# Start-up reordering: input loads moved from the ACT queue to the SP and Pool queues, ternary-weight buffers re-aliased, and the W2 split deferred

A Trainium2 kernel in raw Bass, reviewed for correctness before it was run.

## The reference

~~~python
import numpy as np
import jax
import jax.numpy as jnp
def _softmax(x, axis=-1):
    return jax.nn.softmax(x, axis=axis)
def _gelu(x):
    return jax.nn.gelu(x, approximate=True)
def _silu(x):
    return jax.nn.silu(x)
def _sigmoid(x):
    return jax.nn.sigmoid(x)
def _layernorm(x, axis=-1, eps=1e-05):
    m = jnp.mean(x, axis=axis, keepdims=True)
    v = jnp.var(x, axis=axis, keepdims=True)
    return (x - m) / jnp.sqrt(v + eps)
def _scatter_add(tgt, idx, src, axis=0):
    return tgt.at[idx].add(src)
def _segment_sum(src, seg, n):
    return jax.ops.segment_sum(src, seg, n)
kernel_name = 'mk_prb_d1_jaxref_r4_a7c8ca'
def setup_inputs(seed: int=0):
    np.random.seed(seed)
    _w = jnp.asarray
    def _L0_attn_setup():
        import jax, jax.numpy as jnp
        import numpy as np
        B, T, D_IN, D_PROJ, D_OUT, MEM = (8, 512, 256, 256, 256, 40)
        def _fsmn_memory(p, memory_weights):
            M = memory_weights.shape[0] - 1
            b, t, d = p.shape
            rhs = memory_weights[1:][::-1].T[:, None, :]
            lhs = jnp.pad(p.transpose(0, 2, 1), ((0, 0), (0, 0), (M - 1, 0)))
            band = jax.lax.conv_general_dilated(lhs, rhs, window_strides=(1,), padding='VALID', feature_group_count=d, dimension_numbers=('NCH', 'OIH', 'NCH')).transpose(0, 2, 1)
            cs = jnp.cumsum(p, axis=1)
            band_sum = cs - jnp.pad(cs, ((0, 0), (M, 0), (0, 0)))[:, :t]
            total = cs[:, -1:]
            return band + memory_weights[0] * (total - band_sum)
        key = jax.random.key(seed)
        k1, k2, k3, k4 = jax.random.split(key, 4)
        x = jax.random.normal(k1, (B, T, D_IN), dtype=jnp.float32)
        lim1 = np.sqrt(6.0 / (D_IN + D_PROJ))
        lim2 = np.sqrt(6.0 / (D_PROJ + D_OUT))
        limm = np.sqrt(6.0 / (MEM + 1 + D_PROJ))
        W1 = jax.random.uniform(k2, (D_IN, D_PROJ), minval=-lim1, maxval=lim1, dtype=jnp.float32)
        W2 = jax.random.uniform(k3, (D_PROJ, D_OUT), minval=-lim2, maxval=lim2, dtype=jnp.float32)
        mw = jax.random.uniform(k4, (MEM + 1, D_PROJ), minval=-limm, maxval=limm, dtype=jnp.float32)
        mw = mw.at[0].set(0.0)
        bias1 = jnp.ones((D_PROJ,), dtype=jnp.float32)
        bias2 = jnp.ones((D_OUT,), dtype=jnp.float32)
        return {'input_data': x, 'W1': W1, 'bias1': bias1, 'W2': W2, 'bias2': bias2, 'memory_weights': mw}
    _L0_attn_in = _L0_attn_setup()
    def _L0_ffn_setup():
        import jax, jax.numpy as jnp
        import numpy as np
        THRESH_FACTOR = 0.7
        def ternary_quantize(w):
            delta = THRESH_FACTOR * jnp.mean(jnp.abs(w))
            return jnp.where(w > delta, 1.0, jnp.where(w < -delta, -1.0, 0.0)).astype(w.dtype)
        key = jax.random.key(seed)
        k1, k2, k3 = jax.random.split(key, 3)
        B, S, D_IN, D_OUT = (8, 1024, 256, 256)
        inp = {'input': jax.random.normal(k1, (B, S, D_IN), dtype=jnp.float32), 'weight': jax.random.normal(k2, (D_OUT, D_IN), dtype=jnp.float32) * (1.0 / np.sqrt(D_IN)), 'alpha': jnp.ones((1,), dtype=jnp.float32), 'bias': jax.random.normal(k3, (D_OUT,), dtype=jnp.float32) * (1.0 / np.sqrt(D_IN))}
        return inp
    _L0_ffn_in = _L0_ffn_setup()
    _d = {'L0_attn_input_data': _L0_attn_in['input_data'], 'L0_attn_W1': _L0_attn_in['W1'], 'L0_attn_bias1': _L0_attn_in['bias1'], 'L0_attn_W2': _L0_attn_in['W2'], 'L0_attn_bias2': _L0_attn_in['bias2'], 'L0_attn_memory_weights': _L0_attn_in['memory_weights'], 'L0_ffn_weight': _L0_ffn_in['weight'], 'L0_ffn_alpha': _L0_ffn_in['alpha'], 'L0_ffn_bias': _L0_ffn_in['bias']}
    _x0 = _d['L0_attn_input_data']
    _d['L0_attn_input_data'] = jax.random.normal(jax.random.fold_in(jax.random.key(seed), 1), (2, 2048, 256), dtype=_x0.dtype)
    del _x0
    return _d
def reference(L0_attn_input_data, L0_attn_W1, L0_attn_bias1, L0_attn_W2, L0_attn_bias2, L0_attn_memory_weights, L0_ffn_weight, L0_ffn_alpha, L0_ffn_bias):
    def _L0_attn_ref(input_data, W1, bias1, W2, bias2, memory_weights):
        import jax, jax.numpy as jnp
        import numpy as np
        B, T, D_IN, D_PROJ, D_OUT, MEM = (8, 512, 256, 256, 256, 40)
        def _fsmn_memory(p, memory_weights):
            M = memory_weights.shape[0] - 1
            b, t, d = p.shape
            rhs = memory_weights[1:][::-1].T[:, None, :]
            lhs = jnp.pad(p.transpose(0, 2, 1), ((0, 0), (0, 0), (M - 1, 0)))
            band = jax.lax.conv_general_dilated(lhs, rhs, window_strides=(1,), padding='VALID', feature_group_count=d, dimension_numbers=('NCH', 'OIH', 'NCH')).transpose(0, 2, 1)
            cs = jnp.cumsum(p, axis=1)
            band_sum = cs - jnp.pad(cs, ((0, 0), (M, 0), (0, 0)))[:, :t]
            total = cs[:, -1:]
            return band + memory_weights[0] * (total - band_sum)
        p = jnp.matmul(input_data, W1) + bias1
        p = _fsmn_memory(p, memory_weights)
        return jnp.matmul(p, W2) + bias2
    def _L0_ffn_ref(input, weight, alpha, bias):
        import jax, jax.numpy as jnp
        import numpy as np
        THRESH_FACTOR = 0.7
        def ternary_quantize(w):
            delta = THRESH_FACTOR * jnp.mean(jnp.abs(w))
            return jnp.where(w > delta, 1.0, jnp.where(w < -delta, -1.0, 0.0)).astype(w.dtype)
        w_ternary = ternary_quantize(weight)
        w_eff = w_ternary * alpha
        out = jnp.einsum('bsd,od->bso', input, w_eff) + bias
        return out
    x = L0_attn_input_data
    xn = _layernorm(x, axis=-1)
    x = x + _L0_attn_ref(xn, L0_attn_W1, L0_attn_bias1, L0_attn_W2, L0_attn_bias2, L0_attn_memory_weights) + _L0_ffn_ref(xn, L0_ffn_weight, L0_ffn_alpha, L0_ffn_bias)
    return x
_drawn_inputs = setup_inputs
def setup_inputs(seed=0):
    import zlib
    import numpy as np
    out = dict(_drawn_inputs(seed))
    spreads = {'L0_attn_bias1': (1.0, 0.6), 'L0_attn_bias2': (1.0, 0.6)}
    factors = {'L0_ffn_bias': 8.0}
    for name, (base, spread) in spreads.items():
        noise = np.random.default_rng([zlib.crc32(name.encode()), seed]).standard_normal(out[name].shape)
        drawn = base * np.exp(spread * noise) if base else spread * noise
        out[name] = jnp.asarray(drawn.astype(out[name].dtype))
    for name, factor in factors.items():
        out[name] = (out[name] * factor).astype(out[name].dtype)
    return out
~~~

## The kernel before

This version passed the check below.

~~~python
import concourse.bass as bass
from concourse import mybir
from contextlib import ExitStack
def fsmn_ternary_layer(nc, x_in, W1_in, b1_in, W2_in, b2_in, mw_in, w_in, alpha_in, bias_in,
                       ident_in, tapsum_in, out):
    f32 = mybir.dt.float32
    f32r = mybir.dt.float32r
    ALU = mybir.AluOpType
    ACT = mybir.ActivationFunctionType
    AX = mybir.AxisListType
    B, S, D = x_in.shape
    TAPS = mw_in.shape[0] - 1
    P = 128
    KH = D // P
    TILES = B * S // P
    CH = 4
    N = CH * P
    CHUNKS = TILES // CH
    CPB = CHUNKS // B
    L = 32
    Q = P // L
    NB = S // L
    LAGS = (TAPS + L - 2) // L + 1
    LEAD = LAGS - 1
    G = KH * L
    GS = 4
    SLOTS = 4
    USES = G // GS // SLOTS
    EARLY = 2
    RUN = LAGS * L
    WROW = P
    assert L - 1 + RUN <= WROW
    C_TAPS, C_TAIL, C_SUM, C_MW0, C_B1, C_ALL = 0, TAPS, 2 * TAPS, 2 * TAPS + 1, 2 * TAPS + 2, 2 * TAPS + 3
    EPS = 1e-5
    THRESH = 0.7 / (D * D)
    x_dram = x_in.rearrange("b (t p) c -> p (b t) c", p=P)
    out_dram = out.rearrange("b (t p) c -> p (b t) c", p=P)
    taps_dram = nc.dram_tensor("padded_taps", [Q, G, WROW], f32, kind="Internal")
    ctx = ExitStack()
    with ctx:
        def sb(name, shape, dt=f32):
            return ctx.enter_context(nc.sbuf_tensor(name, shape, dt))
        def sem(name):
            return ctx.enter_context(nc.semaphore(name))
        x = sb("x", [P, TILES, D])
        p = sb("p", [P, G, B, LEAD + NB])
        runs = sb("runs", [P, G, RUN])
        T = [sb(f"T{s}", [P, GS, LAGS, Q, L]) for s in range(SLOTS)]
        y = sb("y", [P, G, B * NB])
        yT0 = p[:, 0:L, :, :].rearrange("p g b n -> p (g b n)")[:, 0:B * S]
        yT1 = [sb(f"yT1_{j}", [P, N]) for j in range(2)]
        xn = [sb(f"xn{j}", [P, CH, D]) for j in range(2)]
        hi = [[sb(f"hi{j}{h}", [P, N], f32r) for h in range(KH)] for j in range(2)]
        lo = [[sb(f"lo{j}{h}", [P, N], f32r) for h in range(KH)] for j in range(2)]
        ffn = [sb(f"ffn{u}", [P, 2 * D]) for u in range(2)]
        stats = [sb(f"stats{j}", [P, CH, 6]) for j in range(2)]
        meanvar = [sb(f"meanvar{j}", [P, CH, 2]) for j in range(2)]
        var = [sb(f"var{j}", [P, CH]) for j in range(2)]
        std = [sb(f"std{j}", [P, CH]) for j in range(2)]
        rinv = [sb(f"rinv{j}", [P, CH]) for j in range(2)]
        newt = [sb(f"newt{j}", [P, CH]) for j in range(2)]
        newt2 = [sb(f"newt2{j}", [P, CH]) for j in range(2)]
        rstd = [sb(f"rstd{j}", [P, CH]) for j in range(2)]
        shift = [sb(f"shift{j}", [P, CH]) for j in range(2)]
        ident = sb("ident", [P, P])
        ones = sb("ones", [P, P])
        tapsum = sb("tapsum", [TAPS + 2, C_ALL])
        mw = sb("mw", [TAPS + 2, D])
        W1 = sb("W1", [P, KH, D])
        W2 = sb("W2", [P, KH, D])
        W1h, W1l = sb("W1h", [P, KH, D], f32r), sb("W1l", [P, KH, D], f32r)
        W2h, W2l = sb("W2h", [P, KH, D], f32r), sb("W2l", [P, KH, D], f32r)
        w = xn[1][:, 0:KH, :]
        tern = xn[1][:, KH:2 * KH, :]
        wneg = yT1[0][:, :].rearrange("p (h d) -> p h d", h=KH)
        wabs = sb("wabs", [P, 1])
        warm = sb("warm", [P, 1])
        wT = sb("wT", [P, KH, D], f32r)
        delta = sb("delta", [P, 2])
        alpha = sb("alpha", [P, 1])
        biases = sb("biases", [P, 2, D])
        taps = sb("taps", [P, KH, C_ALL])
        wpad = sb("wpad", [P, KH, WROW])
        xsums = sb("xsums", [P, KH, CHUNKS])
        xsum = sb("xsum", [P, KH, B])
        total = sb("total", [P, KH, B])
        b1sum = sb("b1sum", [P, KH])
        const = sb("const", [P, KH, B])
        constT = sb("constT", [P, KH, B, P])
        tail = sb("tail", [P, KH, TAPS])
        biasrow = sb("biasrow", [P, D])
        rows = sb("rows", [P, B, D])
        edge = sb("edge", [TAPS, D])
        def bank(name):
            return ctx.enter_context(nc.psum_tensor(name, [P, N], f32))
        xT_ps = [bank(f"xT_ps{h}") for h in range(KH)]
        pT_ps = [bank(f"pT_ps{h}") for h in range(KH)]
        o_ps = [bank(f"o_ps{u}") for u in range(2)]
        y_ps = [bank(f"y_ps{u}") for u in range(2)]
        x_loaded = [sem(f"x_loaded{k}") for k in range(CHUNKS)]
        W1_loaded, ident_loaded, mw_loaded = sem("W1_loaded"), sem("ident_loaded"), sem("mw_loaded")
        w_loaded, W2_loaded, small_loaded = sem("w_loaded"), sem("W2_loaded"), sem("small_loaded")
        zeroed = sem("zeroed")
        taps_mm, taps_done, wpad_done, taps_stored = sem("taps_mm"), sem("taps_done"), sem("wpad_done"), sem("taps_stored")
        wabs_done, wsum_mm, delta_done, ndelta_done = sem("wabs_done"), sem("wsum_mm"), sem("delta_done"), sem("ndelta_done")
        wneg_done, tern_done, wT_mm, wT_done = sem("wneg_done"), sem("tern_done"), sem("wT_mm"), sem("wT_done")
        W1h_done, W1l_done, W2h_done, W2l_done = sem("W1h_done"), sem("W1l_done"), sem("W2h_done"), sem("W2l_done")
        runs_loaded = sem("runs_loaded")
        T_built = [sem(f"T_built{s}") for s in range(SLOTS)]
        stats_done, agg_done, var_done, std_done = sem("stats_done"), sem("agg_done"), sem("var_done"), sem("std_done")
        rinv_done, newt_done, newt2_done, rstd_done = sem("rinv_done"), sem("newt_done"), sem("newt2_done"), sem("rstd_done")
        shift_done, xn_done = sem("shift_done"), sem("xn_done")
        xT_mm = [sem(f"xT_mm{h}") for h in range(KH)]
        hi_done = [sem(f"hi_done{h}") for h in range(KH)]
        lo_done = [sem(f"lo_done{h}") for h in range(KH)]
        pT_mm = [sem(f"pT_mm{h}") for h in range(KH)]
        p_done = [sem(f"p_done{h}") for h in range(KH)]
        o_mm = [sem(f"o_mm{u}") for u in range(2)]
        o_taken = [sem(f"o_taken{u}") for u in range(2)]
        ffn_added = [sem(f"ffn_added{u}") for u in range(2)]
        xsum_done, total_mm, const_a, const_done = sem("xsum_done"), sem("total_mm"), sem("const_a"), sem("const_done")
        constT_done, tail_done, rows_mm, edge_mm = sem("constT_done"), sem("tail_done"), sem("rows_mm"), sem("edge_mm")
        biasrow_done, rows_done, edge_done, rows_added, edge_added = (
            sem("biasrow_done"), sem("rows_done"), sem("edge_done"), sem("rows_added"), sem("edge_added"))
        y_mm = [sem(f"y_mm{u}") for u in range(2)]
        y_done = [sem(f"y_done{u}") for u in range(2)]
        yT0_done, yT1_done = sem("yT0_done"), sem("yT1_done")
        yhi_done = [sem(f"yhi_done{h}") for h in range(KH)]
        ylo_done = [sem(f"ylo_done{h}") for h in range(KH)]
        out_done = [sem(f"out_done{u}") for u in range(2)]
        out_stored = sem("out_stored")
        ds = bass.ds
        chunk_tiles = lambda k, first=0, count=CH: ds(k * CH + first, count)
        block = ctx.enter_context(nc.Block())
        def build_T(engine, s, q, use):
            rows_q = slice(q * L, (q + 1) * L)
            engine.tensor_copy(T[s][rows_q, :, :, q, :],
                               runs[rows_q, ds(use * (SLOTS * GS) + s * GS, GS), :].rearrange("p g (l j) -> p g l j", j=L)
                               ).then_inc(T_built[s], 1)
        @block.sync
        def _(sp):
            for k in range(CHUNKS):
                sp.dma_start(x[:, k * CH:(k + 1) * CH, :], x_dram[:, k * CH:(k + 1) * CH, :]).then_inc(x_loaded[k], 16)
                if k == 0:
                    sp.dma_start(W1[:, :, :], W1_in.rearrange("(h p) c -> p h c", p=P)).then_inc(W1_loaded, 16)
            with sp.Fori(0, CHUNKS) as k:
                for u in range(2):
                    sp.wait_ge(out_done[u], k + 1)
                    sp.dma_start(out_dram[:, chunk_tiles(k, 2 * u, 2), :], x[:, chunk_tiles(k, 2 * u, 2), :]
                                 ).then_inc(out_stored, 16)
            sp.wait_ge(out_stored, 16 * 2 * CHUNKS)
        @block.gpsimd
        def _(pool):
            nc.gpsimd.memset(ones[:, :], 1.0).then_inc(zeroed, 1)
            nc.gpsimd.memset(wpad[:, :, :], 0.0).then_inc(zeroed, 1)
            for s in range(SLOTS):
                nc.gpsimd.memset(T[s][:, :, :, :, :], 0.0).then_inc(zeroed, 1)
            nc.gpsimd.memset(p[:, :, :, 0:LEAD], 0.0).then_inc(zeroed, 1)
            pool.wait_ge(small_loaded, 16 * 3)
            nc.gpsimd.tensor_tensor(biasrow[:, :], biases[:, 0, :], biases[:, 1, :], ALU.add).then_inc(biasrow_done, 1)
            builds = [(s, q) for s in range(EARLY) for q in range(Q)]
            assert len(builds) <= 2 * (CHUNKS - 1)
            def first_builds(some):
                for s, q in some:
                    if q:
                        pool.wait_ge(T_built[s], q)
                    elif s:
                        pool.wait_ge(T_built[s - 1], Q)
                    build_T(nc.gpsimd, s, q, 0)
                if some:
                    s, q = some[-1]
                    pool.wait_ge(T_built[s], q + 1)
            for k in range(CHUNKS):
                if k == 1:
                    pool.wait_ge(runs_loaded, 16 * Q)
                    pool.wait_ge(zeroed, 3 + SLOTS)
                    pool.wait_ge(biasrow_done, 1)
                if k:
                    pool.wait_ge(ffn_added[1], k)
                    first_builds(builds[(k - 1) * 2:k * 2])
                for u in range(2):
                    pool.wait_ge(o_taken[u], k + 1)
                    at = x[:, chunk_tiles(k, 2 * u, 2), :]
                    nc.gpsimd.tensor_tensor(at, at, ffn[u][:, :].rearrange("p (t c) -> p t c", t=2),
                                            ALU.add).then_inc(ffn_added[u], 1)
            pool.wait_ge(ffn_added[1], CHUNKS)
            pool.wait_ge(rows_done, 1)
            for b in range(B):
                with pool.Fori(0, 2 * CPB) as k:
                    at = x[:, ds(k * 2 + b * (2 * 2 * CPB), 2), :]
                    pool.wait_ge(ffn_added[1], CHUNKS)
                    nc.gpsimd.tensor_tensor(at, at, rows[:, b:b + 1, :].to_broadcast([P, 2, D]),
                                            ALU.add).then_inc(rows_added, 1)
            pool.wait_ge(edge_done, 1)
            pool.wait_ge(rows_added, 2 * CHUNKS)
            for b in range(B):
                at = x[0:TAPS, b * CPB * CH, :]
                if b:
                    pool.wait_ge(edge_added, b)
                nc.gpsimd.tensor_tensor(at, at, edge[:, :], ALU.add).then_inc(edge_added, 1)
            pool.wait_ge(edge_added, B)
            def y_low(k, j):
                pool.wait_ge(yhi_done[0], k + 1)
                nc.gpsimd.tensor_tensor(lo[j][0][:, :], yT0[:, ds(k * N, N)], hi[j][0][:, :].bitcast(f32),
                                        ALU.subtract).then_inc(ylo_done[0], 1)
            with pool.Fori(0, CHUNKS // 2) as i:
                for j in range(2):
                    y_low(2 * i + j, j)
        @block.scalar
        def _(act):
            act.dma_start(ident[:, :], ident_in).then_inc(ident_loaded, 16)
            act.dma_start(mw[0:TAPS + 1, :], mw_in).then_inc(mw_loaded, 16)
            act.dma_start(mw[TAPS + 1:TAPS + 2, :], b1_in.rearrange("(a c) -> a c", a=1)).then_inc(mw_loaded, 16)
            act.dma_start(tapsum[:, :], tapsum_in).then_inc(mw_loaded, 16)
            act.dma_start(w, w_in.rearrange("(h p) d -> p h d", p=P)).then_inc(w_loaded, 16)
            act.dma_start(alpha[:, :], alpha_in.partition_broadcast(P)).then_inc(small_loaded, 16)
            act.dma_start(biases[:, 0, :], b2_in.partition_broadcast(P)).then_inc(small_loaded, 16)
            act.dma_start(biases[:, 1, :], bias_in.partition_broadcast(P)).then_inc(small_loaded, 16)
            act.dma_start(W2[:, :, :], W2_in.rearrange("(h p) c -> p h c", p=P)).then_inc(W2_loaded, 16)
            def root(k, j):
                act.wait_ge(var_done, k + 1)
                nc.scalar.activation(std[j][:, :], var[j][:, :], ACT.Sqrt).then_inc(std_done, 1)
            def normalise(k, j, reused):
                act.wait_ge(shift_done, k + 1)
                if reused:
                    act.wait_ge(xT_mm[KH - 1], k - 1)
                for t in range(CH):
                    last = nc.scalar.activation(xn[j][:, t, :], x[:, k * CH + t, :], ACT.Identity,
                                                bias=shift[j][:, t:t + 1], scale=rstd[j][:, t:t + 1])
                last.then_inc(xn_done, 1)
            def x_high(k, j, reused):
                for h in range(KH):
                    act.wait_ge(xT_mm[h], k + 1)
                    if reused and h == 0:
                        act.wait_ge(o_mm[1], k - 1)
                    nc.scalar.activation(hi[j][h][:, :], xT_ps[h][:, :], ACT.Copy,
                                         accum_out=xsums[:, h, ds(k, 1)]).then_inc(hi_done[h], 1)
            def take_ffn(k):
                for u in range(2):
                    act.wait_ge(o_mm[u], k + 1)
                    act.wait_ge(ffn_added[u], k)
                    nc.scalar.activation(ffn[u][:, :], o_ps[u][:, :], ACT.Copy,
                                         scale=alpha[:, 0:1]).then_inc(o_taken[u], 1)
            act.wait_ge(zeroed, 1)
            nc.scalar.activation(warm[:, :], ones[:, 0:1], ACT.Sqrt)
            root(0, 0)
            act.wait_ge(W1_loaded, 16)
            nc.scalar.activation(W1h[:, :, :], W1[:, :, :], ACT.Copy).then_inc(W1h_done, 1)
            normalise(0, 0, False)
            act.wait_ge(w_loaded, 16)
            nc.scalar.activation(wneg, w, ACT.Abs, accum_out=wabs[:, 0:1]).then_inc(wabs_done, 1)
            root(1, 1)
            x_high(0, 0, False)
            act.wait_ge(W2_loaded, 16)
            nc.scalar.activation(W2h[:, :, :], W2[:, :, :], ACT.Copy).then_inc(W2h_done, 1)
            act.wait_ge(wT_mm, 1)
            nc.scalar.activation(wT[:, :, :], y_ps[1][:, :].rearrange("p (h o) -> p h o", h=KH),
                                 ACT.Copy).then_inc(wT_done, 1)
            act.wait_ge(wpad_done, 1)
            for q in range(Q):
                act.dma_start(taps_dram[q, :, :].rearrange("(h r) x -> r h x", h=KH),
                              wpad[q * L:(q + 1) * L, :, :]).then_inc(taps_stored, 16)
            act.wait_ge(taps_stored, 16 * Q)
            for q in range(Q):
                act.dma_start(runs[q * L:(q + 1) * L, :, :],
                              bass.AP(tensor=taps_dram, offset=q * G * WROW, ap=[[1, L], [WROW, G], [1, RUN]])
                              ).then_inc(runs_loaded, 16)
            act.wait_ge(small_loaded, 16 * 3)
            def first_phase(k, j, more=2):
                if more >= 1:
                    normalise(k + 1, 1 - j, True)
                if more >= 2:
                    root(k + 2, j)
                if more >= 1:
                    x_high(k + 1, 1 - j, True)
                take_ffn(k)
            for j in range(2):
                first_phase(j, j)
            with act.Fori(1, CHUNKS // 2 - 1) as i:
                for j in range(2):
                    first_phase(2 * i + j, j)
            first_phase(CHUNKS - 2, 0, more=1)
            first_phase(CHUNKS - 1, 1, more=0)
            def take_y(i, s):
                act.wait_ge(y_mm[s % 2], i * (SLOTS // 2) + s // 2 + 1)
                nc.scalar.activation(y[:, ds(i * (SLOTS * GS) + s * GS, GS), :],
                                     y_ps[s % 2][:, :].rearrange("p (g n) -> p g n", g=GS),
                                     ACT.Copy).then_inc(y_done[s % 2], 1)
            with act.Fori(0, USES) as i:
                for s in range(SLOTS):
                    take_y(i, s)
            def y_high(k, j):
                act.wait_ge(o_mm[1], k + CHUNKS - 1)
                act.wait_ge(yT0_done, k + 1)
                nc.scalar.activation(hi[j][0][:, :], yT0[:, ds(k * N, N)], ACT.Copy).then_inc(yhi_done[0], 1)
                act.wait_ge(yT1_done, k + 1)
                nc.scalar.activation(hi[j][1][:, :], yT1[j][:, :], ACT.Copy).then_inc(yhi_done[1], 1)
            with act.Fori(0, CHUNKS // 2) as i:
                for j in range(2):
                    y_high(2 * i + j, j)
        @block.vector
        def _(dve):
            V = nc.vector
            def statistics(k, j):
                dve.wait_ge(x_loaded[k], 16)
                for t in range(CH):
                    last = V.bn_stats(stats[j][:, t, :], x[:, k * CH + t, :])
                last.then_inc(stats_done, 1)
                dve.wait_ge(stats_done, k + 1)
                for t in range(CH):
                    last = V.bn_aggr(meanvar[j][:, t, :], stats[j][:, t, :])
                last.then_inc(agg_done, 1)
                dve.wait_ge(agg_done, k + 1)
                V.tensor_scalar(var[j][:, :], meanvar[j][:, :, 1], EPS, None, ALU.add).then_inc(var_done, 1)
            def invert(k, j):
                dve.wait_ge(std_done, k + 1)
                V.reciprocal(rinv[j][:, :], std[j][:, :]).then_inc(rinv_done, 1)
            def newton_a(k, j):
                dve.wait_ge(rinv_done, k + 1)
                V.scalar_tensor_tensor(newt[j][:, :], rinv[j][:, :], -0.5, rinv[j][:, :],
                                       ALU.mult, ALU.mult).then_inc(newt_done, 1)
            def newton_b(k, j):
                dve.wait_ge(newt_done, k + 1)
                V.tensor_tensor(newt2[j][:, :], newt[j][:, :], var[j][:, :], ALU.mult).then_inc(newt2_done, 1)
            def newton_c(k, j):
                dve.wait_ge(newt2_done, k + 1)
                V.scalar_tensor_tensor(rstd[j][:, :], newt2[j][:, :], 1.5, rinv[j][:, :],
                                       ALU.add, ALU.mult).then_inc(rstd_done, 1)
            def shifts(k, j):
                dve.wait_ge(rstd_done, k + 1)
                V.scalar_tensor_tensor(shift[j][:, :], meanvar[j][:, :, 0], -1.0, rstd[j][:, :],
                                       ALU.mult, ALU.mult).then_inc(shift_done, 1)
            def x_low(k, j, h):
                dve.wait_ge(hi_done[h], k + 1)
                V.tensor_tensor(lo[j][h][:, :], xT_ps[h][:, :], hi[j][h][:, :].bitcast(f32),
                                ALU.subtract).then_inc(lo_done[h], 1)
            def to_filter_layout(k, h):
                dve.wait_ge(pT_mm[h], k + 1)
                dst = p[:, h * L:(h + 1) * L, ds(k // CPB, 1), ds((k % CPB) * (N // L) + LEAD, N // L)]
                V.transpose(dst.rearrange("p r b n -> p (b n) r"),
                            pT_ps[h][:, :].rearrange("p (n i) -> p n i", i=L)[:, :, ::-1]).then_inc(p_done[h], 1)
            statistics(0, 0)
            invert(0, 0)
            newton_a(0, 0)
            newton_b(0, 0)
            newton_c(0, 0)
            shifts(0, 0)
            statistics(1, 1)
            dve.wait_ge(W1h_done, 1)
            V.tensor_tensor(W1l[:, :, :], W1[:, :, :], W1h[:, :, :].bitcast(f32), ALU.subtract).then_inc(W1l_done, 1)
            dve.wait_ge(taps_mm, 1)
            V.tensor_copy(taps[:, :, :], y_ps[0][:, 0:KH * C_ALL].rearrange("p (h c) -> p h c", h=KH)).then_inc(taps_done, 1)
            dve.wait_ge(zeroed, 2)
            V.tensor_copy(wpad[:, :, L - 1:L - 1 + TAPS],
                          y_ps[0][:, 0:KH * C_ALL].rearrange("p (h c) -> p h c", h=KH)[:, :, 0:TAPS]).then_inc(wpad_done, 1)
            dve.wait_ge(wsum_mm, 1)
            V.tensor_scalar(delta[:, 0:1], y_ps[1][:, 0:1], THRESH, None, ALU.mult).then_inc(delta_done, 1)
            V.tensor_scalar(delta[:, 1:2], y_ps[1][:, 0:1], -THRESH, None, ALU.mult).then_inc(ndelta_done, 1)
            dve.wait_ge(ndelta_done, 1)
            V.tensor_scalar(wneg, w, delta[:, 1:2], None, ALU.is_lt).then_inc(wneg_done, 1)
            dve.wait_ge(wneg_done, 1)
            V.scalar_tensor_tensor(tern, w, delta[:, 0:1], wneg, ALU.is_gt, ALU.subtract).then_inc(tern_done, 1)
            x_low(0, 0, 0)
            x_low(0, 0, 1)
            invert(1, 1)
            newton_a(1, 1)
            newton_b(1, 1)
            newton_c(1, 1)
            shifts(1, 1)
            dve.wait_ge(W2h_done, 1)
            V.tensor_tensor(W2l[:, :, :], W2[:, :, :], W2h[:, :, :].bitcast(f32), ALU.subtract).then_inc(W2l_done, 1)
            def first_phase(k, j, more=2):
                if more >= 2:
                    statistics(k + 2, j)
                to_filter_layout(k, 0)
                if more >= 2:
                    invert(k + 2, j)
                to_filter_layout(k, 1)
                if more >= 2:
                    newton_a(k + 2, j)
                if more >= 1:
                    x_low(k + 1, 1 - j, 0)
                if more >= 2:
                    newton_b(k + 2, j)
                if more >= 1:
                    x_low(k + 1, 1 - j, 1)
                if more >= 2:
                    newton_c(k + 2, j)
                    shifts(k + 2, j)
            for k in range(CHUNKS - 2):
                first_phase(k, k % 2)
            first_phase(CHUNKS - 2, 0, more=1)
            V.tensor_reduce(xsum[:, :, :], xsums[:, :, :].rearrange("p h (b k) -> p h b k", b=B),
                            axis=AX.X, op=ALU.add).then_inc(xsum_done, 1)
            first_phase(CHUNKS - 1, 1, more=0)
            V.tensor_tensor(b1sum[:, :], taps[:, :, C_B1], taps[:, :, C_SUM], ALU.mult).then_inc(const_a, 1)
            for h in range(KH):
                last = V.tensor_scalar(tail[:, h, :], taps[:, h, C_TAIL:C_TAIL + TAPS], taps[:, h, C_B1:C_B1 + 1], None, ALU.mult)
            last.then_inc(tail_done, 1)
            dve.wait_ge(total_mm, 1)
            for h in range(KH):
                V.scalar_tensor_tensor(total[:, h, :], taps[:, h, C_B1:C_B1 + 1].to_broadcast([P, B]), float(S),
                                       xT_ps[0][:, B * h:B * h + B], ALU.mult, ALU.add).then_inc(const_a, 1)
            dve.wait_ge(const_a, 1 + KH)
            for h in range(KH):
                V.tensor_scalar(const[:, h, :], total[:, h, :], taps[:, h, C_MW0:C_MW0 + 1], b1sum[:, h:h + 1],
                                ALU.mult, ALU.add).then_inc(const_done, 1)
            dve.wait_ge(const_done, KH)
            V.tensor_copy(constT[:, :, :, :], const[:, :, :].unsqueeze(3).to_broadcast([P, KH, B, P])).then_inc(constT_done, 1)
            dve.wait_ge(rows_mm, 1)
            dve.wait_ge(biasrow_done, 1)
            for b in range(B):
                last = V.tensor_tensor(rows[:, b, :], xT_ps[1][:, b * D:(b + 1) * D], biasrow[:, :], ALU.add)
            last.then_inc(rows_done, 1)
            dve.wait_ge(edge_mm, 1)
            V.tensor_copy(edge[:, :], pT_ps[0][0:TAPS, 0:D]).then_inc(edge_done, 1)
            def from_filter_layout(dst, k, h):
                src = y[:, h * L:(h + 1) * L, ds(k * (N // L), N // L)].rearrange("p r n -> p n r")
                return V.transpose(dst.rearrange("p (n i) -> p n i", i=L), src)
            dve.wait_ge(runs_loaded, 16 * Q)
            dve.wait_ge(zeroed, 3 + SLOTS)
            for s in range(EARLY, SLOTS):
                for q in range(Q):
                    build_T(V, s, q, 0)
            def rebuild_slot(i, s):
                dve.wait_ge(y_mm[s % 2], (i - 1) * (SLOTS // 2) + s // 2 + 1)
                for q in range(Q):
                    build_T(V, s, q, i)
            assert USES // KH + 1 == USES - 1
            with dve.Fori(1, USES - 1) as i:
                for s in range(SLOTS):
                    rebuild_slot(i, s)
            for u in range(2):
                dve.wait_ge(y_done[u], G // GS // KH // 2)
            for s in range(SLOTS):
                rebuild_slot(USES - 1, s)
                for k in range(s * CHUNKS // SLOTS, (s + 1) * CHUNKS // SLOTS):
                    from_filter_layout(yT0[:, ds(k * N, N)], k, 0).then_inc(yT0_done, 1)
            for u in range(2):
                dve.wait_ge(y_done[u], G // GS // 2)
            def y_second_half(k, j):
                from_filter_layout(yT1[j][:, :], k, 1).then_inc(yT1_done, 1)
                dve.wait_ge(yhi_done[1], k + 1)
                V.tensor_tensor(lo[j][1][:, :], yT1[j][:, :], hi[j][1][:, :].bitcast(f32),
                                ALU.subtract).then_inc(ylo_done[1], 1)
            def finish(k):
                for u in range(2):
                    dve.wait_ge(o_mm[u], k + CHUNKS + 1)
                    at = x[:, chunk_tiles(k, 2 * u, 2), :]
                    V.tensor_tensor(at, o_ps[u][:, :].rearrange("p (t c) -> p t c", t=2), at,
                                    ALU.add).then_inc(out_done[u], 1)
            y_second_half(0, 0)
            dve.wait_ge(rows_added, 2 * CHUNKS)
            dve.wait_ge(edge_added, B)
            for k in range(CHUNKS):
                if k + 1 < CHUNKS:
                    y_second_half(k + 1, (k + 1) % 2)
                finish(k)
        @block.tensor
        def _(pe):
            mm = nc.tensor.matmul
            def transposes(k, j):
                pe.wait_ge(xn_done, k + 1)
                for h in range(KH):
                    pe.wait_ge(lo_done[h], k)
                    for t in range(CH):
                        last = nc.tensor.transpose(xT_ps[h][:, t * P:(t + 1) * P], xn[j][:, t, h * P:(h + 1) * P], ident[:, :])
                    last.then_inc(xT_mm[h], 1)
            def project(k, j):
                for h in range(KH):
                    pe.wait_ge(p_done[h], k)
                    hs = slice(h * P, (h + 1) * P)
                    for d in range(KH):
                        if h == 0:
                            pe.wait_ge(hi_done[d], k + 1)
                        mm(pT_ps[h][:, :], W1h[:, d, hs], hi[j][d][:, :], start=(d == 0), stop=False)
                        mm(pT_ps[h][:, :], W1l[:, d, hs], hi[j][d][:, :], start=False, stop=False)
                    for d in range(KH):
                        if h == 0:
                            pe.wait_ge(lo_done[d], k + 1)
                        last = mm(pT_ps[h][:, :], W1h[:, d, hs], lo[j][d][:, :], start=False, stop=(d == KH - 1))
                    last.then_inc(pT_mm[h], 1)
            def feed_forward(k, j):
                for u in range(2):
                    pe.wait_ge(o_taken[u], k)
                    for t in range(2):
                        cols = slice((2 * u + t) * P, (2 * u + t + 1) * P)
                        for d in range(KH):
                            mm(o_ps[u][:, t * D:(t + 1) * D], hi[j][d][:, cols], wT[:, d, :], start=(d == 0), stop=False)
                            last = mm(o_ps[u][:, t * D:(t + 1) * D], lo[j][d][:, cols], wT[:, d, :],
                                      start=False, stop=(d == KH - 1))
                    last.then_inc(o_mm[u], 1)
            pe.wait_ge(mw_loaded, 16 * 3)
            for h in range(KH):
                last = mm(y_ps[0][:, h * C_ALL:(h + 1) * C_ALL], mw[:, h * P:(h + 1) * P], tapsum[:, :], start=True, stop=True)
            last.then_inc(taps_mm, 1)
            pe.wait_ge(ident_loaded, 16)
            transposes(0, 0)
            pe.wait_ge(zeroed, 1)
            pe.wait_ge(wabs_done, 1)
            mm(y_ps[1][:, 0:1], ones[:, :], wabs[:, :], start=True, stop=True).then_inc(wsum_mm, 1)
            pe.wait_ge(tern_done, 1)
            for d in range(KH):
                for o in range(KH):
                    last = nc.tensor.transpose(y_ps[1][:, d * D + o * P:d * D + (o + 1) * P], tern[:, o, d * P:(d + 1) * P], ident[:, :])
            last.then_inc(wT_mm, 1)
            pe.wait_ge(W1l_done, 1)
            pe.wait_ge(W1h_done, 1)
            def first_phase(k, j, more=True):
                project(k, j)
                if more:
                    transposes(k + 1, 1 - j)
                feed_forward(k, j)
            pe.wait_ge(wT_done, 1)
            for j in range(2):
                first_phase(j, j)
            with pe.Fori(1, CHUNKS // 2 - 1) as i:
                for j in range(2):
                    first_phase(2 * i + j, j)
            first_phase(CHUNKS - 2, 0)
            first_phase(CHUNKS - 1, 1, more=False)
            pe.wait_ge(xsum_done, 1)
            for h in range(KH):
                for d in range(KH):
                    last = mm(xT_ps[0][:, B * h:B * h + B], W1[:, d, h * P:(h + 1) * P], xsum[:, d, :],
                              start=(d == 0), stop=(d == KH - 1))
            last.then_inc(total_mm, 1)
            def filter_slot(i, s):
                pe.wait_ge(T_built[s], Q * (i + 1))
                pe.wait_ge(y_done[s % 2], i * (SLOTS // 2) + s // 2)
                for g in range(GS):
                    for lag in range(LAGS):
                        moving = p[:, ds(i * (SLOTS * GS) + s * GS + g, 1), :, LEAD - lag:LEAD - lag + NB]
                        last = mm(y_ps[s % 2][:, g * B * NB:(g + 1) * B * NB], T[s][:, g, lag, :, :].rearrange("p q j -> p (q j)"),
                                  moving.rearrange("p g b n -> p (g b) n"), start=(lag == 0), stop=(lag == LAGS - 1))
                last.then_inc(y_mm[s % 2], 1)
            for h in range(KH):
                pe.wait_ge(p_done[h], CHUNKS)
            pe.wait_ge(zeroed, 3 + SLOTS)
            filter_slot(0, 0)
            pe.wait_ge(constT_done, 1)
            pe.wait_ge(tail_done, 1)
            for b in range(B):
                for h in range(KH):
                    last = mm(xT_ps[1][:, b * D:(b + 1) * D], constT[:, h, b, :], W2[:, h, :], start=(h == 0), stop=(h == KH - 1))
            last.then_inc(rows_mm, 1)
            for h in range(KH):
                last = mm(pT_ps[0][0:TAPS, 0:D], tail[:, h, :], W2[:, h, :], start=(h == 0), stop=(h == KH - 1))
            last.then_inc(edge_mm, 1)
            for s in range(1, SLOTS):
                filter_slot(0, s)
            with pe.Fori(1, USES) as i:
                for s in range(SLOTS):
                    filter_slot(i, s)
            pe.wait_ge(W2l_done, 1)
            for u in range(2):
                pe.wait_ge(o_taken[u], CHUNKS)
            def output(k, j):
                for h in range(KH):
                    pe.wait_ge(yhi_done[h], k + 1)
                    pe.wait_ge(ylo_done[h], k + 1)
                for u in range(2):
                    pe.wait_ge(out_done[u], k)
                    for t in range(2):
                        cols = slice((2 * u + t) * P, (2 * u + t + 1) * P)
                        dst = o_ps[u][:, t * D:(t + 1) * D]
                        for h in range(KH):
                            mm(dst, hi[j][h][:, cols], W2h[:, h, :], start=(h == 0), stop=False)
                            mm(dst, hi[j][h][:, cols], W2l[:, h, :], start=False, stop=False)
                            last = mm(dst, lo[j][h][:, cols], W2h[:, h, :], start=False, stop=(h == KH - 1))
                    last.then_inc(o_mm[u], 1)
            for j in range(2):
                output(j, j)
            with pe.Fori(1, CHUNKS // 2) as i:
                for j in range(2):
                    output(2 * i + j, j)
_INS = ["L0_attn_input_data", "L0_attn_W1", "L0_attn_bias1", "L0_attn_W2", "L0_attn_bias2",
        "L0_attn_memory_weights", "L0_ffn_weight", "L0_ffn_alpha", "L0_ffn_bias"]
def _constants(taps):
    import numpy as np
    m = np.zeros((taps + 2, 2 * taps + 3), np.float32)
    for d in range(taps):
        m[1 + d, d] = 1
        m[0, d] = -1
        m[1 + d, taps:taps + d] = -1
        m[0, taps + d] = taps - 1 - d
    m[1:taps + 1, 2 * taps] = 1
    m[0, 2 * taps] = -taps
    m[0, 2 * taps + 1] = 1
    m[taps + 1, 2 * taps + 2] = 1
    return {"ident": np.eye(128, dtype=np.float32), "tapsum": m}
def kernel(**inputs):
    import numpy as np
    import concourse.bacc as bacc
    from concourse.bass_utils import run_bass_kernel_spmd
    nc = bacc.Bacc("TRN2", target_bir_lowering=False, num_devices=1)
    arrays, args = {}, []
    consts = _constants(inputs["L0_attn_memory_weights"].shape[0] - 1)
    for name, a in [(n, inputs[n]) for n in _INS] + list(consts.items()):
        a = np.ascontiguousarray(a)
        arrays[f"in_{name}_dram"] = a
        args.append(nc.dram_tensor(f"in_{name}_dram", a.shape, mybir.dt.from_np(a.dtype), kind="ExternalInput").ap())
    shape = inputs["L0_attn_input_data"].shape
    args.append(nc.dram_tensor("out_dram", shape, mybir.dt.float32, kind="ExternalOutput").ap())
    fsmn_ternary_layer(nc, *args)
    r = run_bass_kernel_spmd(nc, [arrays], core_ids=[0])
    return r.results[0]["out_dram"]
~~~

## The change

The change shortens the kernel's start-up. ACT stops issuing DMAs: SP issues most loads in the order in which they are needed, and Pool issues the three small broadcasts. The raw ternary weight and its quantised form move from `xn[1]` to the two `ffn` buffers. The high/low split of `W2`, needed only for the output projection, moves behind the first phase. On the PE, `project(0, 0)` runs before the ternary transposes.

~~~diff
--- before.py
+++ after.py
@@ -69,10 +69,9 @@
         W1 = sb("W1", [P, KH, D])
         W2 = sb("W2", [P, KH, D])
         W1h, W1l = sb("W1h", [P, KH, D], f32r), sb("W1l", [P, KH, D], f32r)
         W2h, W2l = sb("W2h", [P, KH, D], f32r), sb("W2l", [P, KH, D], f32r)
-        w = xn[1][:, 0:KH, :]
-        tern = xn[1][:, KH:2 * KH, :]
+        w, tern = (ffn[u][:, :].rearrange("p (h d) -> p h d", h=KH) for u in range(2))
         wneg = yT1[0][:, :].rearrange("p (h d) -> p h d", h=KH)
         wabs = sb("wabs", [P, 1])
         warm = sb("warm", [P, 1])
         wT = sb("wT", [P, KH, D], f32r)
@@ -138,12 +137,34 @@
                                runs[rows_q, ds(use * (SLOTS * GS) + s * GS, GS), :].rearrange("p g (l j) -> p g l j", j=L)
                                ).then_inc(T_built[s], 1)
         @block.sync
         def _(sp):
-            for k in range(CHUNKS):
+            def load_x(k):
                 sp.dma_start(x[:, k * CH:(k + 1) * CH, :], x_dram[:, k * CH:(k + 1) * CH, :]).then_inc(x_loaded[k], 16)
-                if k == 0:
-                    sp.dma_start(W1[:, :, :], W1_in.rearrange("(h p) c -> p h c", p=P)).then_inc(W1_loaded, 16)
+            load_x(0)
+            sp.dma_start(ident[:, :], ident_in).then_inc(ident_loaded, 16)
+            sp.dma_start(W1[:, :, :], W1_in.rearrange("(h p) c -> p h c", p=P)).then_inc(W1_loaded, 16)
+            load_x(1)
+            sp.dma_start(w, w_in.rearrange("(h p) d -> p h d", p=P)).then_inc(w_loaded, 16)
+            sp.dma_start(mw[0:TAPS + 1, :], mw_in).then_inc(mw_loaded, 16)
+            sp.dma_start(mw[TAPS + 1:TAPS + 2, :], b1_in.rearrange("(a c) -> a c", a=1)).then_inc(mw_loaded, 16)
+            sp.dma_start(tapsum[:, :], tapsum_in).then_inc(mw_loaded, 16)
+            for k in range(2, CHUNKS // 2):
+                load_x(k)
+            sp.wait_ge(wpad_done, 1)
+            for q in range(Q):
+                sp.dma_start(taps_dram[q, :, :].rearrange("(h r) x -> r h x", h=KH),
+                             wpad[q * L:(q + 1) * L, :, :]).then_inc(taps_stored, 16)
+            for k in range(CHUNKS // 2, CHUNKS // 2 + 2):
+                load_x(k)
+            sp.wait_ge(taps_stored, 16 * Q)
+            for q in range(Q):
+                sp.dma_start(runs[q * L:(q + 1) * L, :, :],
+                             bass.AP(tensor=taps_dram, offset=q * G * WROW, ap=[[1, L], [WROW, G], [1, RUN]])
+                             ).then_inc(runs_loaded, 16)
+            for k in range(CHUNKS // 2 + 2, CHUNKS):
+                load_x(k)
+            sp.dma_start(W2[:, :, :], W2_in.rearrange("(h p) c -> p h c", p=P)).then_inc(W2_loaded, 16)
             with sp.Fori(0, CHUNKS) as k:
                 for u in range(2):
                     sp.wait_ge(out_done[u], k + 1)
                     sp.dma_start(out_dram[:, chunk_tiles(k, 2 * u, 2), :], x[:, chunk_tiles(k, 2 * u, 2), :]
@@ -155,8 +176,11 @@
             nc.gpsimd.memset(wpad[:, :, :], 0.0).then_inc(zeroed, 1)
             for s in range(SLOTS):
                 nc.gpsimd.memset(T[s][:, :, :, :, :], 0.0).then_inc(zeroed, 1)
             nc.gpsimd.memset(p[:, :, :, 0:LEAD], 0.0).then_inc(zeroed, 1)
+            pool.dma_start(alpha[:, :], alpha_in.partition_broadcast(P)).then_inc(small_loaded, 16)
+            pool.dma_start(biases[:, 0, :], b2_in.partition_broadcast(P)).then_inc(small_loaded, 16)
+            pool.dma_start(biases[:, 1, :], bias_in.partition_broadcast(P)).then_inc(small_loaded, 16)
             pool.wait_ge(small_loaded, 16 * 3)
             nc.gpsimd.tensor_tensor(biasrow[:, :], biases[:, 0, :], biases[:, 1, :], ALU.add).then_inc(biasrow_done, 1)
             builds = [(s, q) for s in range(EARLY) for q in range(Q)]
             assert len(builds) <= 2 * (CHUNKS - 1)
@@ -207,17 +231,8 @@
                 for j in range(2):
                     y_low(2 * i + j, j)
         @block.scalar
         def _(act):
-            act.dma_start(ident[:, :], ident_in).then_inc(ident_loaded, 16)
-            act.dma_start(mw[0:TAPS + 1, :], mw_in).then_inc(mw_loaded, 16)
-            act.dma_start(mw[TAPS + 1:TAPS + 2, :], b1_in.rearrange("(a c) -> a c", a=1)).then_inc(mw_loaded, 16)
-            act.dma_start(tapsum[:, :], tapsum_in).then_inc(mw_loaded, 16)
-            act.dma_start(w, w_in.rearrange("(h p) d -> p h d", p=P)).then_inc(w_loaded, 16)
-            act.dma_start(alpha[:, :], alpha_in.partition_broadcast(P)).then_inc(small_loaded, 16)
-            act.dma_start(biases[:, 0, :], b2_in.partition_broadcast(P)).then_inc(small_loaded, 16)
-            act.dma_start(biases[:, 1, :], bias_in.partition_broadcast(P)).then_inc(small_loaded, 16)
-            act.dma_start(W2[:, :, :], W2_in.rearrange("(h p) c -> p h c", p=P)).then_inc(W2_loaded, 16)
             def root(k, j):
                 act.wait_ge(var_done, k + 1)
                 nc.scalar.activation(std[j][:, :], var[j][:, :], ACT.Sqrt).then_inc(std_done, 1)
             def normalise(k, j, reused):
@@ -246,26 +261,15 @@
             root(0, 0)
             act.wait_ge(W1_loaded, 16)
             nc.scalar.activation(W1h[:, :, :], W1[:, :, :], ACT.Copy).then_inc(W1h_done, 1)
             normalise(0, 0, False)
+            root(1, 1)
             act.wait_ge(w_loaded, 16)
             nc.scalar.activation(wneg, w, ACT.Abs, accum_out=wabs[:, 0:1]).then_inc(wabs_done, 1)
-            root(1, 1)
             x_high(0, 0, False)
-            act.wait_ge(W2_loaded, 16)
-            nc.scalar.activation(W2h[:, :, :], W2[:, :, :], ACT.Copy).then_inc(W2h_done, 1)
             act.wait_ge(wT_mm, 1)
             nc.scalar.activation(wT[:, :, :], y_ps[1][:, :].rearrange("p (h o) -> p h o", h=KH),
                                  ACT.Copy).then_inc(wT_done, 1)
-            act.wait_ge(wpad_done, 1)
-            for q in range(Q):
-                act.dma_start(taps_dram[q, :, :].rearrange("(h r) x -> r h x", h=KH),
-                              wpad[q * L:(q + 1) * L, :, :]).then_inc(taps_stored, 16)
-            act.wait_ge(taps_stored, 16 * Q)
-            for q in range(Q):
-                act.dma_start(runs[q * L:(q + 1) * L, :, :],
-                              bass.AP(tensor=taps_dram, offset=q * G * WROW, ap=[[1, L], [WROW, G], [1, RUN]])
-                              ).then_inc(runs_loaded, 16)
             act.wait_ge(small_loaded, 16 * 3)
             def first_phase(k, j, more=2):
                 if more >= 1:
                     normalise(k + 1, 1 - j, True)
@@ -280,8 +284,10 @@
                 for j in range(2):
                     first_phase(2 * i + j, j)
             first_phase(CHUNKS - 2, 0, more=1)
             first_phase(CHUNKS - 1, 1, more=0)
+            act.wait_ge(W2_loaded, 16)
+            nc.scalar.activation(W2h[:, :, :], W2[:, :, :], ACT.Copy).then_inc(W2h_done, 1)
             def take_y(i, s):
                 act.wait_ge(y_mm[s % 2], i * (SLOTS // 2) + s // 2 + 1)
                 nc.scalar.activation(y[:, ds(i * (SLOTS * GS) + s * GS, GS), :],
                                      y_ps[s % 2][:, :].rearrange("p (g n) -> p g n", g=GS),
@@ -347,29 +353,27 @@
             shifts(0, 0)
             statistics(1, 1)
             dve.wait_ge(W1h_done, 1)
             V.tensor_tensor(W1l[:, :, :], W1[:, :, :], W1h[:, :, :].bitcast(f32), ALU.subtract).then_inc(W1l_done, 1)
+            invert(1, 1)
+            newton_a(1, 1)
+            dve.wait_ge(zeroed, 2)
             dve.wait_ge(taps_mm, 1)
-            V.tensor_copy(taps[:, :, :], y_ps[0][:, 0:KH * C_ALL].rearrange("p (h c) -> p h c", h=KH)).then_inc(taps_done, 1)
-            dve.wait_ge(zeroed, 2)
             V.tensor_copy(wpad[:, :, L - 1:L - 1 + TAPS],
                           y_ps[0][:, 0:KH * C_ALL].rearrange("p (h c) -> p h c", h=KH)[:, :, 0:TAPS]).then_inc(wpad_done, 1)
+            V.tensor_copy(taps[:, :, :], y_ps[0][:, 0:KH * C_ALL].rearrange("p (h c) -> p h c", h=KH)).then_inc(taps_done, 1)
+            newton_b(1, 1)
+            newton_c(1, 1)
+            shifts(1, 1)
+            x_low(0, 0, 0)
+            x_low(0, 0, 1)
             dve.wait_ge(wsum_mm, 1)
             V.tensor_scalar(delta[:, 0:1], y_ps[1][:, 0:1], THRESH, None, ALU.mult).then_inc(delta_done, 1)
             V.tensor_scalar(delta[:, 1:2], y_ps[1][:, 0:1], -THRESH, None, ALU.mult).then_inc(ndelta_done, 1)
             dve.wait_ge(ndelta_done, 1)
             V.tensor_scalar(wneg, w, delta[:, 1:2], None, ALU.is_lt).then_inc(wneg_done, 1)
             dve.wait_ge(wneg_done, 1)
             V.scalar_tensor_tensor(tern, w, delta[:, 0:1], wneg, ALU.is_gt, ALU.subtract).then_inc(tern_done, 1)
-            x_low(0, 0, 0)
-            x_low(0, 0, 1)
-            invert(1, 1)
-            newton_a(1, 1)
-            newton_b(1, 1)
-            newton_c(1, 1)
-            shifts(1, 1)
-            dve.wait_ge(W2h_done, 1)
-            V.tensor_tensor(W2l[:, :, :], W2[:, :, :], W2h[:, :, :].bitcast(f32), ALU.subtract).then_inc(W2l_done, 1)
             def first_phase(k, j, more=2):
                 if more >= 2:
                     statistics(k + 2, j)
                 to_filter_layout(k, 0)
@@ -429,8 +433,10 @@
             assert USES // KH + 1 == USES - 1
             with dve.Fori(1, USES - 1) as i:
                 for s in range(SLOTS):
                     rebuild_slot(i, s)
+            dve.wait_ge(W2h_done, 1)
+            V.tensor_tensor(W2l[:, :, :], W2[:, :, :], W2h[:, :, :].bitcast(f32), ALU.subtract).then_inc(W2l_done, 1)
             for u in range(2):
                 dve.wait_ge(y_done[u], G // GS // KH // 2)
             for s in range(SLOTS):
                 rebuild_slot(USES - 1, s)
@@ -489,32 +495,34 @@
                             mm(o_ps[u][:, t * D:(t + 1) * D], hi[j][d][:, cols], wT[:, d, :], start=(d == 0), stop=False)
                             last = mm(o_ps[u][:, t * D:(t + 1) * D], lo[j][d][:, cols], wT[:, d, :],
                                       start=False, stop=(d == KH - 1))
                     last.then_inc(o_mm[u], 1)
-            pe.wait_ge(mw_loaded, 16 * 3)
-            for h in range(KH):
-                last = mm(y_ps[0][:, h * C_ALL:(h + 1) * C_ALL], mw[:, h * P:(h + 1) * P], tapsum[:, :], start=True, stop=True)
-            last.then_inc(taps_mm, 1)
             pe.wait_ge(ident_loaded, 16)
             transposes(0, 0)
             pe.wait_ge(zeroed, 1)
             pe.wait_ge(wabs_done, 1)
             mm(y_ps[1][:, 0:1], ones[:, :], wabs[:, :], start=True, stop=True).then_inc(wsum_mm, 1)
-            pe.wait_ge(tern_done, 1)
-            for d in range(KH):
-                for o in range(KH):
-                    last = nc.tensor.transpose(y_ps[1][:, d * D + o * P:d * D + (o + 1) * P], tern[:, o, d * P:(d + 1) * P], ident[:, :])
-            last.then_inc(wT_mm, 1)
+            pe.wait_ge(mw_loaded, 16 * 3)
+            for h in range(KH):
+                last = mm(y_ps[0][:, h * C_ALL:(h + 1) * C_ALL], mw[:, h * P:(h + 1) * P], tapsum[:, :], start=True, stop=True)
+            last.then_inc(taps_mm, 1)
             pe.wait_ge(W1l_done, 1)
             pe.wait_ge(W1h_done, 1)
             def first_phase(k, j, more=True):
                 project(k, j)
                 if more:
                     transposes(k + 1, 1 - j)
                 feed_forward(k, j)
+            project(0, 0)
+            pe.wait_ge(tern_done, 1)
+            for d in range(KH):
+                for o in range(KH):
+                    last = nc.tensor.transpose(y_ps[1][:, d * D + o * P:d * D + (o + 1) * P], tern[:, o, d * P:(d + 1) * P], ident[:, :])
+            last.then_inc(wT_mm, 1)
+            transposes(1, 1)
             pe.wait_ge(wT_done, 1)
-            for j in range(2):
-                first_phase(j, j)
+            feed_forward(0, 0)
+            first_phase(1, 1)
             with pe.Fori(1, CHUNKS // 2 - 1) as i:
                 for j in range(2):
                     first_phase(2 * i + j, j)
             first_phase(CHUNKS - 2, 0)
~~~

## The check

The check is the build for the chip, then a run in the instruction-level simulator with its race detector on. The run must end, and the outputs must be finite and agree with the reference within bounds. The ways it can end:

A. it passes
B. a data race: two accesses to the same memory (SBUF, PSUM or DRAM) that nothing orders, a PSUM bank conflict among them
C. a semaphore race: a wait that different increments can meet, or an increment or clear that is not ordered with a wait and can change what the wait sees
D. deadlock or hang: instructions wait on each other for ever, whether the build finds the cycle, the simulator stops, or the run times out
E. NaN or inf turns up in an output or on the way
F. wrong values: finite, but they differ from the reference by more than the check allows
G. a read of memory that was never written or still holds another tile's data, or an access out of bounds
H. the build refuses the kernel: no space, an operand or instruction that the hardware rules do not allow, or a check of the builder such as low-precision accumulation
I. the chip stops the program with an error

## The review, before the run

Sizes: CHUNKS = 8, Q = 4, SLOTS = 4, USES = 4, LAGS = 3, KH = 2.

**Least trusted place: `W2`.** It has two kinds of reader.
- The split (`W2h` on ACT, `W2l` on DVE) feeds `output`.
- The PE also reads raw `W2` in the bias matmuls: `mm(xT_ps[1][:, b * D:(b + 1) * D], constT[:, h, b, :], W2[:, h, :], ...)`, and in the edge matmul with `tail`.

The PE has no `W2_loaded` wait of its own. In the old version the order was indirect. ACT waited `W2_loaded` early and raised `W2h_done`. DVE waited on that before its first phase, so every later `p_done`, `tail_done` and `constT_done` carried it to the PE.

In the new version the load is the last one SP issues, after `load_x(7)`. ACT waits for it only after `first_phase(CHUNKS - 1, 1, more=0)`. DVE waits `W2h_done` only after `with dve.Fori(1, USES - 1)`.

Among what the PE has waited for before `rows_mm`:
- `p_done` >= 8, `zeroed`, `xsum_done`, `T_built[0]` >= 4, `constT_done` and `tail_done`. DVE and Pool raise these without having observed `W2_loaded`.
- `y_done[0]` >= 0 in `filter_slot(0, 0)`, which holds trivially.
- `o_taken` from the first phase, which ACT raises before its `W2_loaded` wait.

The first `y_done` wait that could carry the load is `filter_slot(0, 2)`, after the bias and edge matmuls. `x_loaded[7]` does not help. It belongs to an earlier DMA, and the Trainium skill's "DMA: Bandwidth & Descriptors" page says only the full semaphore count shows that a DMA's data has landed.

So the SP DMA write of `W2` and the PE reads are unordered. In time the 256 KiB load very likely lands during the first phase, so values would be right, but a happens-before detector should report it.

**Checked and found safe**
- `w` in `ffn[0]`, `tern` in `ffn[1]`: `take_ffn(0)` overwrites them after `o_mm[u]` >= 1. That follows `wT_done`, hence `wT_mm` and `tern_done`, so all readers are finished.
- `wneg` in `yT1[0]`: the ACT Abs output is ordered before DVE's overwrite through `wabs_done` and `wsum_mm`. Its later use as `wneg` is by DVE itself, behind its wait on `wneg_done`.
- `wpad`: the memset is ordered by `dve.wait_ge(zeroed, 2)`, and the SP store waits `wpad_done`.
- `taps_dram`: four stores give 64, and SP waits `16 * Q` before the reads.
- `taps`: `taps_done` is never waited on, but `newton_c` waits `newt2_done`, raised by a later DVE instruction than the copy.
- `y_ps[0]`: taps matmul, then DVE reads behind `taps_mm`. The PE next writes it after `p_done` = 8.
- `y_ps[1]`: the column-0 sum, DVE reads, `tern_done`, transposes, ACT copy and `wT_done` form a chain.
- `xT_ps`: `transposes(1, 1)` still waits `lo_done[h]` >= 1.
- `W1` raw in `total_mm`: covered by the PE's `W1h_done` wait. `W2` has no counterpart.
- `output`: `W2l_done` implies `W2h_done`.
- `mw_loaded` and `small_loaded`: three DMAs each, waited at the full 48.

**Deadlock.** SP stops on `wpad_done`. That needs x chunks 0 and 1, ident, W1, `w` and `mw`, all issued earlier. DVE `invert(1, 1)` needs `root(1, 1)`, which needs `statistics(1, 1)`, earlier on DVE. ACT waits `wT_mm`, which needs `project(0, 0)` and `x_low(0, ...)`; these need `x_high(0)`, earlier on ACT. `transposes(1, 1)` needs `normalise(1)`, which follows the `wT` copy. DVE's late `W2h_done` wait depends on ACT work that does not wait for it. No cycle.

**Build, shapes and numerics.** No allocation is added, and SBUF use stays near 204 KiB. `ffn[u]` is 512 wide, so the 2 x 256 view fits. The Pool broadcasts are plain copies without a cast. The arithmetic is unchanged.

Chances: A 7%, B 86%, C 1%, D 2%, E 0.5%, F 1%, G 1.5%, H 0.5%, I 0.5%.

Forecast: B

## The result

The version failed with a data race.

~~~text
RaceCondition: Single-core race (core 0)
READ(W2) without proper synchronization with prior op WRITE(W2) that updates W2_loaded to 16, but this READ only waited on W2_loaded >= 0. The prior op is SDMA packets on HWDGE queue of SP (qSPDynamicHW) engines 0,1,2,3,4,5,6,7,8,9,10,11,12,13,14,15 (#22 on engine 0).
Prior Instruction I-76 :  SP DMACopy out=[dt.float32@W2_set:[[512, 128], [256, 2], [1, 256]]] in=[dt.float32@in_L0_attn_W2_dram_set:[[256, 128], [32768, 2], [1, 256]]] queue=qSPDynamicHW mode=Copy oob_is_err=True cce_op=AluOpType.bypass single_packet=False ant_dge_precooked=True  update:S[W2_loaded]+=16
Current Instruction I-1429 :  PE Matmult wait:S[tail_done]>=1 out=[dt.float32@xT_ps1_set:[[512, 128], [1, 256]]] in=[dt.float32@W2_set:[[512, 128], [1, 256]], dt.float32@constT_set:[[512, 128], [1, 128]]] start_tensor_calc=True stop_tensor_calc=False tile_size=(128, 128) tile_position=(0, 0) 
~~~

## The repair

A later version passed the same check. Against the failing version:

~~~diff
--- before.py
+++ after.py
@@ -546,6 +546,7 @@
                 pe.wait_ge(p_done[h], CHUNKS)
             pe.wait_ge(zeroed, 3 + SLOTS)
             filter_slot(0, 0)
+            pe.wait_ge(W2_loaded, 16)
             pe.wait_ge(constT_done, 1)
             pe.wait_ge(tail_done, 1)
             for b in range(B):
~~~

## Why

**The fault.** `W2` is read in two ways. ACT and DVE split it into `W2h` and `W2l` for `output`. The PE also reads the raw tile directly, in the row-bias matmuls and the edge matmuls:

`mm(xT_ps[1][:, b * D:(b + 1) * D], constT[:, h, b, :], W2[:, h, :], ...)`

`mm(pT_ps[0][0:TAPS, 0:D], tail[:, h, :], W2[:, h, :], ...)`

The PE never waited on `W2_loaded`, in the old version or the new one.

**Why the old version was ordered.** ACT ran `act.wait_ge(W2_loaded, 16)` during start-up. After it, ACT copied `wT` and raised `wT_done`. The PE ran `pe.wait_ge(wT_done, 1)` before its first phase, so it was already behind the load. A second path ran through `W2h_done` to DVE and on to `tail_done` and `constT_done`.

**What the change did.** It moved the `W2_loaded` wait on ACT behind `first_phase(CHUNKS - 1, 1, more=0)`. It also moved DVE's `W2h_done` wait behind `with dve.Fori(1, USES - 1)`. Every semaphore count the PE waits for before the bias matmuls is now raised by the DMA of another load or by an engine that has not yet waited for this one. Among them:
- `wT_done` and `o_taken`, raised by ACT before its wait.
- `p_done`, `xsum_done`, `constT_done` and `tail_done`, raised by DVE before its wait.
- `T_built[0]` and `zeroed`, raised by Pool before any of its waits that could carry the load.

In `filter_slot`, the wait is `y_done[s % 2]` >= `i * 2 + s // 2`. Slot 0 of trip 0 asks for 0, which holds at once. The first value that could carry the load is 1, at slot 2, and that comes after the bias and edge matmuls.

**How the message arises.** The writer named is the SP DMA into `W2`. The reader is a PE matmul into `xT_ps1` with `start_tensor_calc=True`, which means h = 0. It carries `wait:S[tail_done]>=1`, the wait directly before the loop, so it is the b = 0 trip. The detector finds that this read knows only `W2_loaded >= 0`, while the DMA raises it to 16.

The load is also the last DMA SP issues before the output stores. That brings the write closer in time to the read, but it is not what removed the order. With the early ACT wait kept, `wT_done` would still have carried it (not run).

**The repair.** The single line `pe.wait_ge(W2_loaded, 16)` stands before the bias loop. `W2_loaded` has exactly one increment of 16, so the wait means the whole tile has landed. The PE executes its waits in order, so the same line covers every bias matmul and the edge matmuls after them. This is a cure and not a silencing, because the reader now waits on the writer's own completion.

It adds no cycle. SP issues the load before its first `out_done` wait. SP's earlier waits, on `wpad_done` and `taps_stored`, need nothing from the PE later than this point.

The repaired version differs by that line alone and passed. The re-aliased `w` and `tern`, the moved loads, the reordered DVE and PE start-up and the deferred split therefore did not need to change for this check.

**Not settled.** Nothing shown says whether the load had landed in simulated time when the matmul read it, nor whether the failing version's values would have been right.

## On a chip

The hazard is real on a chip: nothing holds the PE back until `W2` is in SBUF, so a late load would give wrong row-bias and edge terms with no error. The Trainium skill's "DMA: Bandwidth & Descriptors" page says that only the full completion count shows that the data has landed. In the code's order the read comes after chunk 7 has been loaded, normalised and projected, so the load would probably win in most runs; no run shows this.

## The review in hindsight

The review named the fault and the letter. The deciding step was to look for raw readers of `W2` besides the split, and then to list waits the PE performs before `rows_mm` and ask of each whether its raiser had observed `W2_loaded`. Working out `y_done[0]` >= 0 for `filter_slot(0, 0)` closed the path through `take_y`, and the contrast with `W1`, which the PE's `W1h_done` wait covers, confirmed the gap. It also kept apart the probable timing ("very likely lands during the first phase") and the missing order, which is what the detector judges.

One detail is incomplete. For the old version it gives the path through DVE ("DVE waited on that before its first phase"). A shorter path went straight from ACT to the PE: ACT raised `wT_done` after its `W2_loaded` wait, and the PE waited for `wT_done` before its first phase. The verdict is unaffected, because the change cuts both paths.

## What to carry to other kernels

When a wait on a load is moved later on one engine, list every engine that reads the loaded tile, not only the one that holds the wait. A reader may have been ordered solely through semaphores that engine raised afterwards. For each such reader, look for a wait ahead of the read that can be met only by an increment raised after its raiser had observed the load's full count; if there is none, wait for the full count of the load's own semaphore before the read, and check that this wait closes no cycle. For such a reader, a DMA's place in its queue or a long stretch of work in between is not by itself an order.
